# A change to a kernel

A Trainium2 kernel in raw Bass. Each change is traced through the code before it is run; then its result is given, and at the end why.

## The inputs

From the reference program:

~~~python
kernel_name = 'mk_cond_resid_d2_seqx_r4_3362b5'
~~~

The reference program's inputs, by name, type and shape:

~~~text
x: float32 [32, 64, 1024]
itok_B_8_3872: int32 [32]
itok_B_3_7: int32 [32]
L0_cond_log_dt: float32 [64]
L0_cond_C: float32 [64, 64, 2]
L0_cond_log_A_real: float32 [64, 64]
L0_cond_A_imag: float32 [64, 64]
L0_cond_D: float32 [64]
L1_cond_weight: float32 [8, 1024, 1024]
~~~

## The kernel

This version passes the check below. Parts that the changes do not touch are left out, as marked.

~~~python
import math
from contextlib import ExitStack
import concourse.bass as bass
from concourse import mybir
class Chain:
    def __init__(self, engine, semaphore):
        self.engine, self.semaphore, self.base, self.n = engine, semaphore, 0, 0
    def turn(self, base):
        self.base, self.n = base, 0
    def mark(self, instruction):
        self.n += 1
        instruction.then_inc(self.semaphore, 1)
    def link(self, instruction):
        self.mark(instruction)
        self.engine.wait_ge(self.semaphore, self.base + self.n)
def ssm_conv_then_adapter_kernel(nc, x_in, control_in, params_in, w_in, out):
    f32, f32r, f16, i32 = mybir.dt.float32, mybir.dt.float32r, mybir.dt.float16, mybir.dt.int32
    ALU = mybir.AluOpType
    ACT = mybir.ActivationFunctionType
    AX = mybir.AxisListType.X
    P = 128
    B, H, L = out.shape
    N = P // 2
    NA = w_in.shape[0]
    NB = L // P
    COL = NB * B
    GH = 8
    NG = H // GH
    NPAIR = GH // 2
    S = 32
    KROW = L + P
    COPIES = 4
    RUN = P // COPIES
    Q = 4
    CQ = NB // Q
    SLOTS = (B + NA) // 2
    SURE = B // 2
    POS = 2 * (SLOTS + 1)
    FIELDS = 8
    F_B0, F_B1, F_FIRST, F_ADAPTER, F_TWO, F_ACTIVE, F_NUMBER, F_ODD = range(FIELDS)
    EARLY_QUARTERS = (2, 5)
    WARM_START, WARM_MIDDLE = 26, 12
    PEEL = 4
    HALF = L // 2
    MAG_PARTS = ((0, 2 * GH), (2 * GH, H - 2 * GH))
    INV_2PI = 1.0 / (2.0 * math.pi)
    TWO_PI_HI = 6.28125
    TWO_PI_LO = 2.0 * math.pi - TWO_PI_HI
    PI_BELOW = 3.141592
# ... lines 50 to 53 left out
    with ctx:
        def sem(name):
            return ctx.enter_context(nc.semaphore(name))
        def tile(where, name, shape, dt=f32):
            return where.enter_context(nc.sbuf_tensor(name, shape, dt))
# ... lines 59 to 69 left out
        with ExitStack() as early:
# ... lines 71 to 73 left out
            scratch = tile(early, "scratch", [P, 10 * H])
            magnitude = tile(early, "magnitude", [P, NPAIR, 2 * COL])
            tile(early, "rest_of_lower_quarters_of_w_lo", [P, NB // 2 * L - GH * S - GH - P - 10 * H - NPAIR * 2 * COL])
            x16 = tile(early, "x16", [P, 2, 2, GH * COL], f16)
        w_lo = tile(ctx, "w_lo", [P, NB, L], f32r)
# ... lines 79 to 87 left out
            ctl = tile(early, "ctl", [P, 1024])
        w_raw = tile(ctx, "w_raw", [P, NB, L])
        def raw(s, q):
            if isinstance(s, int) and s == 0 and q < 2:
                return w_raw_early[:, CQ * (1 - q):CQ * (2 - q), :]
            return w_raw[:, CQ * q:CQ * (q + 1), :]
        with ExitStack() as early:
            strips = tile(early, "strips", [P, NPAIR, 2, L])
            mid = tile(early, "mid", [P, 2, 2, COL])
            small = tile(early, "small", [P, 38 * H])
# ... lines 98 to 102 left out
        def small_tile(n, dt=f32, parts=P):
            v = small[0:parts, taken[0]:taken[0] + n]
            taken[0] += n
            assert taken[0] <= 38 * H
            return v if dt == f32 else v.bitcast(dt)
# ... lines 108 to 137 left out
        x_exponent = small_tile(2, i32)
        x_sums = small_tile(NPAIR)
        x_bound = small_tile(1)
        power = small_tile(2 * S)
# ... lines 142 to 144 left out
        t_iota = small_tile(NB)
        least_adapter = small_tile(1, i32, 1)
        at = [0]
        def ctl_tile(n, dt=f32, parts=B):
            v = ctl[0:parts, at[0]:at[0] + n]
            at[0] += n
            assert at[0] <= 1024
            return v if dt == f32 else v.bitcast(dt)
        control = ctl_tile(2 * B + 1, i32, P)
        lens_i, ids_i = control[:, 0:B], control[0:B, B:2 * B + 1]
        lens = ctl_tile(B, parts=P)
        ids = ctl_tile(B + 1)
        wrap = ctl_tile(B + 1)
        own = ids[:, B:B + 1]
        below = ctl_tile(B)
        same = ctl_tile(B)
        rank = ctl_tile(1)
        iota_a = ctl_tile(NA)
        is_a = ctl_tile(NA * B)
        count = ctl_tile(NA)
        pairs_i = ctl_tile(NA, i32)
        less = ctl_tile(NA)
        before = ctl_tile(1)
        pos = ctl_tile(1)
        iota_pos = ctl_tile(POS)
        match = ctl_tile(POS)
        values = ctl_tile(3)
        row = ctl_tile(7 * POS)[0:1, :].rearrange("p (f n) -> p f n", f=7)
        banks = [ctx.enter_context(nc.psum_tensor(f"bank{i}", [P, 512], f32)) for i in range(8)]
        conv_ps = banks[0:NPAIR]
        k_ps = banks[4]
        table_ps = banks[5]
        k_bound_ps, x_bound_ps = banks[6][:, 0:H], banks[7][:, 0:NPAIR]
        slot_ps = [[banks[0], banks[1]], [banks[2], banks[3]]]
        k_dram = nc.dram_tensor("k_padded", [H, COPIES, KROW], f32, kind="Internal")
        k_rows = k_dram[:, :, P:KROW].rearrange("(g h) q (a b) -> g q a h b", g=NG, a=S)
        def strip_source(h):
            return bass.AP(tensor=k_dram, offset=h * COPIES * KROW + P, ap=[[KROW - RUN, COPIES], [-1, RUN], [1, L]])
# ... lines 183 to 187 left out
        dve_step, pool_step = sem("dve_step"), sem("pool_step")
# ... lines 189 to 193 left out
        coef_ready = sem("coef_ready")
        least_ready, slots_placed = sem("least_ready"), sem("slots_placed")
        table_rows, table_ready = sem("table_rows"), sem("table_ready")
        angle_step = sem("angle_step")
        angle_ready, sine_ready = sem("angle_ready"), sem("sine_ready")
# ... lines 199 to 208 left out
        zeros_ready, zeros_stored = sem("zeros_ready"), sem("zeros_stored")
        strip_in = [[sem(f"strip_in{k}_{e}") for e in range(2)] for k in range(NPAIR)]
        conv_done = sem("conv_done")
        masked = sem("masked")
# ... lines 213 to 222 left out
        NCONST = 17
        block = ctx.enter_context(nc.Block())
        def field(engine, s, f, top):
            return engine.value_load(table[0:1, bass.ds(s * FIELDS + f, 1)], min_val=0, max_val=top)
        def slot_loop(engine, body):
            for s in range(1, PEEL):
                body(s, s % 2, s // 2)
            with engine.Fori(PEEL // 2, SURE // 2) as t:
                for par in range(2):
                    body(2 * t + par, par, t)
            with engine.Fori(SURE // 2, SLOTS // 2) as t:
                for par in range(2):
                    active = field(engine, 2 * t + par, F_ACTIVE, 1)
                    with engine.If(active == 1):
                        body(2 * t + par, par, t)
        def last_slot(engine, body):
            but_two = engine.value_load(table[0:1, SLOTS * FIELDS + F_NUMBER:SLOTS * FIELDS + F_NUMBER + 1],
                                  min_val=SURE - 2, max_val=SLOTS - 2)
            odd = field(engine, SLOTS, F_ODD, 1)
            with engine.If(odd == 1):
                body(but_two, 0)
            with engine.Else():
                body(but_two, 1)
        @block.sync
        def _(sp):
            sp.dma_start(params, params_in).then_inc(params_loaded, 16)
            sp.dma_start(control, control_in).then_inc(control_loaded, 16)
            for g in range(NG):
                sp.dma_start(z_group[:, g, :], x_in[g]).then_inc(x_arrived[g % 2], 16)
                if g > 0:
                    sp.wait_ge(x_arrived[(g - 1) % 2], 16 * ((g - 1) // 2 + 1))
                    sp.sem_inc(x_loaded, 1)
            sp.wait_ge(x_arrived[(NG - 1) % 2], 16 * (NG // 2))
            sp.sem_inc(x_loaded, 1)
            def load_strips(g, k):
                if g > 0:
                    sp.wait_ge(conv_done, (g - 1) * NPAIR + k + 1)
                for e in range(2):
                    sp.dma_start(strips[:, k, e, :], strip_source(g * GH + 2 * k + e)).then_inc(strip_in[k][e], 16)
            def load_weights(s, adapter, q):
                if not (isinstance(s, int) and s == 0):
                    sp.wait_ge(w_lo_ready, Q * (s - 1) + q + 1)
                sp.dma_start(raw(s, q).rearrange("p c n -> p (c n)"),
                             w_in[bass.ds(adapter, 1), q].rearrange("o p n -> (o p) n")
                             ).then_inc(raw_in[q], 16)
            sp.wait_ge(zeros_stored, 16)
            for g in range(NG - 1):
                sp.wait_ge(k_stored, 16 * COPIES * (g + 1))
                for k in range(NPAIR):
                    load_strips(g, k)
                if g in EARLY_QUARTERS:
                    if g == EARLY_QUARTERS[0]:
                        sp.wait_ge(least_ready, 1)
                        first_adapter = sp.value_load(least_adapter[0:1, 0:1], min_val=0, max_val=NA - 1)
                    load_weights(0, first_adapter, EARLY_QUARTERS.index(g))
            sp.wait_ge(k_stored, 16 * COPIES * NG)
            for k in range(NPAIR):
                load_strips(NG - 1, k)
            for q in (2, 3):
                load_weights(0, first_adapter, q)
            sp.wait_ge(table_ready, 1)
            def weights_ahead(s):
                first = field(sp, s, F_FIRST, 1)
                adapter = field(sp, s, F_ADAPTER, NA - 1)
                with sp.If(first == 1):
                    for q in range(Q):
                        load_weights(s, adapter, q)
                with sp.Else():
                    for q in range(Q):
                        sp.wait_ge(raw_in[q], 16 * s)
                        sp.sem_inc(raw_in[q], 16)
            def store_slot(s, par):
                b0 = field(sp, s, F_B0, B - 1)
                b1 = field(sp, s, F_B1, B - 1)
                two = field(sp, s, F_TWO, 1)
                sp.wait_ge(out_act, s + 1)
                sp.wait_ge(out_dve, s + 1)
                sp.dma_start(out[bass.ds(b0, 1)].rearrange("o h n -> (o h) n"),
                             o_tile[0:H, par, :]).then_inc(stored[par], 16)
                sp.dma_start(out[bass.ds(b1, 1)].rearrange("o h n -> (o h) n"),
                             o_tile[H:P, par, :], cond=two == 1).then_inc(stored[par], 16)
            def slot(s, par, t):
                weights_ahead(s + 1)
                store_slot(s - 1, 1 - par)
            def finish_last(m, par):
                store_slot(m + 1, par)
                for parity, value in ((par, 16 * (m + 3 - par)), (1 - par, 16 * (m + 1 + par))):
                    sp.wait_ge(stored[parity], value)
                    sp.sem_inc(all_stored, 1)
            weights_ahead(1)
            slot_loop(sp, slot)
            last_slot(sp, finish_last)
            sp.wait_ge(all_stored, 2)
        @block.gpsimd
        def _(pool):
            chain = Chain(pool, pool_step)
            constant = Chain(pool, consts)
            constant.link(nc.gpsimd.memset(quarter[0:N, :], 0.25))
            constant.link(nc.gpsimd.memset(quarter[N:P, :], 0.0))
            constant.link(nc.gpsimd.memset(halfpi[0:N, :], math.pi / 2))
            constant.link(nc.gpsimd.memset(halfpi[N:P, :], 0.0))
            constant.link(nc.gpsimd.memset(sign[0:N, :], 2.0))
            constant.link(nc.gpsimd.memset(lowest[0:N, :], -PI_BELOW - math.pi / 2))
            constant.link(nc.gpsimd.memset(lowest[N:P, :], -PI_BELOW))
            constant.link(nc.gpsimd.memset(highest[0:N, :], PI_BELOW - math.pi / 2))
            constant.link(nc.gpsimd.memset(highest[N:P, :], PI_BELOW))
# ... lines 329 to 332 left out
            constant.link(nc.gpsimd.iota(t_iota, [[P, NB]], base=0, channel_multiplier=1, **exact))
            constant.link(nc.gpsimd.iota(iota_a, [[1, NA]], base=0, channel_multiplier=0, **exact))
            constant.link(nc.gpsimd.iota(iota_pos, [[1, POS]], base=0, channel_multiplier=0, **exact))
            constant.link(nc.gpsimd.iota(values[:, 1:2], [[1, 1]], base=0, channel_multiplier=1, **exact))
            constant.link(nc.gpsimd.memset(ones[:, :], 1.0))
            chain.link(nc.gpsimd.memset(corner, 0.0))
            chain.link(nc.gpsimd.memset(corner[0:1, 0:1], 1.0))
            chain.link(nc.gpsimd.memset(below, 1.0))
            chain.link(nc.gpsimd.affine_select(out=below, in_=below, compare_op=ALU.is_gt, fill=0.0,
                                               base=0, pattern=[[-1, B]], channel_multiplier=1))
            chain.link(nc.gpsimd.memset(ident[:, :], 1.0))
            chain.link(nc.gpsimd.affine_select(out=ident[:, :], in_=ident[:, :], compare_op=ALU.is_equal, fill=0.0,
                                               base=0, pattern=[[-1, P]], channel_multiplier=1))
            constant.link(nc.gpsimd.memset(values[:, 0:1], 1.0))
            pool.wait_ge(dre_ready, 1)
            for h, n in MAG_PARTS:
                nc.gpsimd.tensor_tensor(mag[:, :, h:h + n, :],
                                        dre[:, h:h + n].unsqueeze(1).unsqueeze(3).to_broadcast([P, 2, n, S]),
                                        power.rearrange("p (e s) -> p e s", e=2).unsqueeze(2).to_broadcast([P, 2, n, S]),
                                        ALU.mult).then_inc(e_ready, 1)
            pool.wait_ge(params_loaded, 16)
# ... lines 354 to 356 left out
            PER = 2
            def left_factor(g):
# ... lines 359 to 363 left out
                chain.link(nc.gpsimd.tensor_tensor(left[:, :, :], factor[:, 0, :, :],
                                                   alpha[:, bass.ds(g * GH, GH)].unsqueeze(2).to_broadcast([P, GH, S]),
                                                   ALU.mult))
                pool.wait_ge(swap_ready, 2 * (g + 1))
                chain.link(nc.gpsimd.tensor_tensor(swapped[:, :, :], swapped[:, :, :],
                                                   beta[:, bass.ds(g * GH, GH)].unsqueeze(2).to_broadcast([P, GH, S]),
                                                   ALU.mult))
                nc.gpsimd.tensor_tensor(left[:, :, :], left[:, :, :], swapped[:, :, :], ALU.add).then_inc(left_ready, 1)
            def add_masked(g, pairs=range(NPAIR)):
                pool.wait_ge(x_loaded, g + 1)
                for k in pairs:
                    n = g * NPAIR + k
                    pool.wait_ge(masked, 2 * (n + 1))
                    nc.gpsimd.tensor_tensor(z_pair[:, bass.ds(n, 1)].rearrange("p o e n -> p (o e n)"),
                                            z_pair[:, bass.ds(n, 1)].rearrange("p o e n -> p (o e n)"),
                                            mid[:, k % 2, :, :].rearrange("p e n -> p (e n)"), ALU.add).then_inc(added, 1)
# ... lines 380 to 388 left out
            def add_identity(s, quarters=range(Q)):
                for q in quarters:
                    pool.wait_ge(raw_in[q], 16 * (s + 1))
                    for c in range(CQ * q, CQ * (q + 1)):
                        diagonal = raw(s, q)[:, c - CQ * q, c * P:(c + 1) * P]
                        nc.gpsimd.tensor_tensor(diagonal, diagonal,
                                                ident[:, :], ALU.add).then_inc(diag_ready, 1)
# ... lines 396 to 400 left out
            def slot(s):
                first = field(pool, s, F_FIRST, 1)
                with pool.If(first == 1):
                    add_identity(s)
                with pool.Else():
                    pool.wait_ge(diag_ready, NB * s)
                    pool.sem_inc(diag_ready, NB)
            pool.wait_ge(table_ready, 1)
            with pool.Fori(1, SLOTS) as s:
                slot(s)
        @block.scalar
        def _(act):
            def magnitudes(part):
                act.wait_ge(e_ready, part + 1)
                h, n = MAG_PARTS[part]
                nc.scalar.activation(mag[:, :, h:h + n, :], mag[:, :, h:h + n, :], ACT.Exp).then_inc(mag_ready, 1)
# ... lines 417 to 419 left out
            def sines(g):
                act.wait_ge(angle_ready, g + 1)
                if not (isinstance(g, int) and g == 0):
                    act.wait_ge(factor_ready, g)
                nc.scalar.activation(sine[:, :, :, :].rearrange("p e h s -> p (e h s)"),
                                     phase[:, :, :, :].rearrange("p e h s -> p (e h s)"),
                                     ACT.Sin, bias=halfpi).then_inc(sine_ready, 1)
            def exchange(g):
                act.wait_ge(factor_ready, g + 1)
                if not (isinstance(g, int) and g == 0):
                    act.wait_ge(left_ready, g)
                nc.scalar.copy(swapped[0:N, :, :], factor[N:P, 0, :, :]).then_inc(swap_ready, 1)
                nc.scalar.copy(swapped[N:P, :, :], factor[0:N, 0, :, :]).then_inc(swap_ready, 1)
            def k_high(g):
                act.wait_ge(k_scaled_ready, g + 1)
                if not (isinstance(g, int) and g == 0):
                    act.wait_ge(k_stored, 16 * COPIES * g)
                nc.scalar.copy(k_tile[:, :, :, 0], k_scaled[:, :, :]).then_inc(k_hi_ready, 1)
            def store_k(g):
                act.wait_ge(k_out, g + 1)
                for q in range(COPIES):
                    act.dma_start(k_rows[bass.ds(g, 1), q].rearrange("o a h b -> (o a) h b"),
                                  k_tile[:, :, :, :].rearrange("a h b two -> a h (b two)").bitcast(f32)
                                  ).then_inc(k_stored, 16)
            def sum_x(g):
                act.wait_ge(x_loaded, g + 1)
                if not (isinstance(g, int) and g == 0):
                    act.wait_ge(x_bound_summed, g)
                for k in range(NPAIR):
                    nc.scalar.activation(magnitude[:, k, :], z_pair[:, bass.ds(g * NPAIR + k, 1)].rearrange("p o e n -> p (o e n)"),
                                         ACT.Abs, accum_out=x_sums[:, k:k + 1]).then_inc(x_sums_ready, 1)
            def x_high(g):
                act.wait_ge(x_scale_ready, g + 1)
                if not (isinstance(g, int) and g < 2):
                    act.wait_ge(conv_done, (g - 1) * NPAIR)
                nc.scalar.activation(x16[:, bass.ds(g % 2, 1), 0, :].rearrange("p o n -> p (o n)"),
                                     z_group[:, bass.ds(g, 1), :].rearrange("p o n -> p (o n)"), ACT.Copy,
                                     scale=x_scale[:, bass.ds(g, 1)]).then_inc(x_hi_ready, 1)
# ... lines 458 to 492 left out
            def split_high(s, quarters=range(Q)):
                for q in quarters:
                    act.wait_ge(diag_ready, NB * s + CQ * (q + 1))
                    if not (isinstance(s, int) and s == 0):
                        act.wait_ge(w_used, Q * (s - 1) + q + 1)
                    elif q >= 2:
                        act.wait_ge(w_lo_ready, Q - q)
                    cs = slice(CQ * q, CQ * (q + 1))
                    nc.scalar.copy(w_hi[:, cs, :].rearrange("p c n -> p (c n)"),
                                   raw(s, q).rearrange("p c n -> p (c n)")).then_inc(w_hi_ready, 1)
            def high_parts(b, par, channels, done):
                for j in range(2):
                    nc.scalar.copy(z_hi[:, par, :, j * H + channels.start:j * H + channels.stop],
                                   z_hcb[:, :, channels, bass.ds(b[j], 1)].rearrange("p c h o -> p c (h o)")
                                   ).then_inc(done, 1)
            def gather_high(s, par):
                b = [field(act, s, f, B - 1) for f in (F_B0, F_B1)]
                if not (isinstance(s, int) and s < 2):
                    act.wait_ge(w_used, Q * (s - 1))
                high_parts(b, par, slice(0, H), z_hi_ready)
            def finish(s, par, t):
                act.wait_ge(w_used, Q * (s + 1))
                if not (isinstance(t, int) and t == 0):
                    act.wait_ge(stored[par], 32 * t)
                nc.scalar.copy(o_tile[:, par, 0:HALF], slot_ps[par][0][:, :]).then_inc(out_act, 1)
            def slot(s, par, t):
                gather_high(s, par)
                first = field(act, s, F_FIRST, 1)
                with act.If(first == 1):
                    split_high(s)
                with act.Else():
                    act.wait_ge(w_hi_ready, Q * s)
                    act.sem_inc(w_hi_ready, Q)
                finish(s - 1, 1 - par, t - 1 + par)
            def finish_last(m, par):
                act.wait_ge(w_used, Q * (m + 2))
                act.wait_ge(stored[par], 16 * (m + (1 - par)))
                nc.scalar.copy(o_tile[:, par, 0:HALF], slot_ps[par][0][:, :]).then_inc(out_act, 1)
            split_high(0, [0, 1])
            act.wait_ge(table_ready, 1)
            first_slot = [field(act, 0, f, B - 1) for f in (F_B0, F_B1)]
            act.wait_ge(added, (NG - 1) * NPAIR)
            act.wait_ge(conv_done, (NG - 1) * NPAIR + 2)
            high_parts(first_slot, 0, slice(0, H - GH), early_hi_ready)
            act.wait_ge(added, NG * NPAIR - 1)
            act.wait_ge(added_last, 1)
            high_parts(first_slot, 0, slice(H - GH, H), z_hi_ready)
# ... lines 540 to 543 left out
        def _(dve):
# ... lines 545 to 549 left out
            def expm1_parts(x, n):
                k, r, e = kint[:, 0:n], rest[:, 0:n], expm[:, 0:n]
                link(v.tensor_scalar(x, x, -87.0, 88.0, ALU.max, ALU.min))
                link(v.tensor_scalar(k, x, LOG2E, None, ALU.mult))
                link(v.scalar_tensor_tensor(r, k, -LN2_HI, x, ALU.mult, ALU.add))
                link(v.scalar_tensor_tensor(r, k, -LN2_LO, r, ALU.mult, ALU.add))
                link(v.tensor_scalar(e, r, 1.0 / math.factorial(7), None, ALU.mult))
                for d in range(6, 0, -1):
                    link(v.scalar_tensor_tensor(e, e, 1.0 / math.factorial(d), r, ALU.add, ALU.mult))
                link(v.tensor_scalar(scale2[:, 0:n], k, 127.0, float(1 << 23), ALU.add, ALU.mult))
            def reduce_angle(r, k, x, quarters, limits, last, link=link):
                if quarters is None:
                    link(v.tensor_scalar(k, x, INV_2PI, None, ALU.mult))
                else:
                    link(v.tensor_scalar(k, x, INV_2PI, quarters, ALU.mult, ALU.add))
                link(v.scalar_tensor_tensor(x, k, -TWO_PI_HI, x, ALU.mult, ALU.add))
                link(v.scalar_tensor_tensor(r, k, -TWO_PI_LO, x, ALU.mult, ALU.add))
                last(v.tensor_scalar(r, r, *limits, ALU.max, ALU.min))
            v.memset(mid[0:H, 0, :, :], 0.0).then_inc(zeros_ready, 1)
            dve.wait_ge(params_loaded, 16)
# ... lines 570 to 573 left out
            chain.mark(v.tensor_copy(phase_dim, dim))
            link(v.tensor_scalar(ang2[:, H:2 * H], dim, 0.5, None, ALU.mult))
            reduce_angle(angle2, kint, ang2, None, (-PI_BELOW, PI_BELOW), lambda i: i.then_inc(angles2, 1))
            dve.wait_ge(consts, NCONST + 1)
            def angles(g):
                steps.turn(4 * g)
                if not (isinstance(g, int) and g == 0):
                    dve.wait_ge(sine_ready, g)
                steps.link(v.tensor_tensor(phase[:, :, :, :],
                                     phase_dim[:, bass.ds(g * GH, GH)].unsqueeze(1).unsqueeze(3).to_broadcast([P, 2, GH, S]),
                                     power.rearrange("p (e s) -> p e s", e=2).unsqueeze(2).to_broadcast([P, 2, GH, S]),
                                     ALU.mult))
                flat = [a[:, :, :, :].rearrange("p e h s -> p (e h s)") for a in (phase, turns, phase)]
                reduce_angle(*flat, quarter, (lowest, highest), lambda i: i.then_inc(angle_ready, 1), steps.link)
            def factors(g):
                dve.wait_ge(sine_ready, g + 1)
                dve.wait_ge(mag_ready, 1 if isinstance(g, int) and g < 2 else 2)
                if not (isinstance(g, int) and g == 0):
                    dve.wait_ge(k_made, g)
                v.tensor_tensor(factor[:, :, :, :], sine[:, :, :, :], mag[:, :, bass.ds(g * GH, GH), :],
                                ALU.mult).then_inc(factor_ready, 1)
            def k_scaled_out(g):
                dve.wait_ge(k_made, g + 1)
                if not (isinstance(g, int) and g == 0):
                    dve.wait_ge(k_hi_ready, g)
                v.tensor_tensor(k_scaled[:, :, :], k_ps[0:S, 0:GH * S].rearrange("a (h b) -> a h b", h=GH),
                                k_scale[0:S, bass.ds(g * GH, GH)].unsqueeze(2).to_broadcast([S, GH, S]),
                                ALU.mult).then_inc(k_scaled_ready, 1)
            def k_low(g):
                dve.wait_ge(k_scaled_ready, g + 1)
                dve.wait_ge(k_hi_ready, g + 1)
                v.tensor_tensor(k_tile[:, :, :, 1], k_scaled[:, :, :], k_tile[:, :, :, 0], ALU.subtract
                                ).then_inc(k_out, 1)
            def powers_of_two(bound, exponent_, negated, scale, inverse, link):
                link(v.tensor_scalar(exponent_, bound.bitcast(i32), 2.0 ** -23, -0.25, ALU.mult, ALU.add))
                link(v.tensor_scalar(negated, exponent_, 18.0, -2.0 ** 23, ALU.max, ALU.mult))
                v.tensor_scalar(scale, negated, 1.0, 268.0 * 2.0 ** 23, ALU.mult, ALU.add)
                link(v.tensor_scalar(inverse, negated, -1.0, -14.0 * 2.0 ** 23, ALU.mult, ALU.add))
            def x_scales(g):
                scale_chain.turn(4 * g)
                dve.wait_ge(x_bound_summed, g + 1)
                one = bass.ds(g, 1)
                scale_chain.link(v.tensor_reduce(x_bound, x_bound_ps, AX, ALU.max))
                powers_of_two(x_bound, x_exponent[:, 0:1], x_exponent[:, 1:2], x_scale_i[:, one], x_inverse_i[:, one],
                              scale_chain.link)
                v.tensor_scalar(xk_inverse[:, bass.ds(g * GH, GH)], k_inverse[:, bass.ds(g * GH, GH)],
                                x_inverse[:, one], None, ALU.mult).then_inc(x_scale_ready, 1)
            def x_low(g):
                dve.wait_ge(x_hi_ready, g + 1)
                buffer = x16[:, bass.ds(g % 2, 1), :, :].rearrange("p o e n -> p (o e) n")
                v.scalar_tensor_tensor(buffer[:, 1, :], z_group[:, bass.ds(g, 1), :].rearrange("p o n -> p (o n)"),
                                       x_scale[:, bass.ds(g, 1)], buffer[:, 0, :],
                                       ALU.mult, ALU.subtract).then_inc(x_lo_ready, 1)
            def mask_pair(g, k):
                n = g * NPAIR + k
                dve.wait_ge(conv_done, n + 1)
                if not (isinstance(n, int) and n < 2):
                    dve.wait_ge(added, n - 1)
                dve.wait_ge(x_scale_ready, g + 1)
                for e in range(2):
                    v.scalar_tensor_tensor(mid[:, k % 2, e, :], conv_ps[k][:, e * COL:(e + 1) * COL],
                                           xk_inverse[:, bass.ds(2 * n + e, 1)],
                                           mask[:, :, :].rearrange("p c b -> p (c b)"),
                                           ALU.mult, ALU.mult).then_inc(masked, 1)
            angles(0)
            def halves(t):
                return t.rearrange("p (e h) -> p e h", e=2)
            def both(t):
                return t.unsqueeze(1).to_broadcast([P, 2, H])
            c_ri2, product2, crossed2 = (halves(t) for t in (c_ri, product, crossed))
            chain.mark(v.tensor_scalar(dre_clamped, dre, 1.0, None, ALU.mult))
            chain.mark(v.tensor_tensor(product[:, 0:H], ea, ea, ALU.mult))
            link(v.tensor_tensor(product[:, H:2 * H], a_im, a_im, ALU.mult))
            link(v.tensor_tensor(inverse, product[:, 0:H], product[:, H:2 * H], ALU.add))
            link(v.reciprocal(inverse, inverse))
            chain.mark(v.tensor_tensor(product2, c_ri2, both(ea), ALU.mult))
            link(v.tensor_tensor(crossed2, c_ri2, both(a_im), ALU.mult))
            chain.mark(v.tensor_tensor(c_over_a[:, 0:H], crossed[:, H:2 * H], product[:, 0:H], ALU.subtract))
            link(v.scalar_tensor_tensor(c_over_a[:, H:2 * H], crossed[:, 0:H], -1.0, product[:, H:2 * H],
                                        ALU.mult, ALU.subtract))
            link(v.tensor_tensor(halves(c_over_a), halves(c_over_a), both(inverse), ALU.mult))
            chain.mark(v.tensor_scalar(signed, c_over_a, sign, None, ALU.mult))
            chain.mark(v.tensor_scalar(turned[:, 0:H], c_over_a[:, H:2 * H], -2.0, None, ALU.mult))
            chain.mark(v.tensor_scalar(turned[:, H:2 * H], c_over_a[:, 0:H], -2.0, None, ALU.mult))
            expm1_parts(dre_clamped, H)
            e, sc = expm[:, 0:H], scale2f[:, 0:H]
            link(v.tensor_tensor(e, e, sc, ALU.mult))
            link(v.scalar_tensor_tensor(e, sc, -1.0, e, ALU.add, ALU.add))
            dve.wait_ge(sin2_ready, 1)
            half_sin, full_sin = sin2[:, H:2 * H], sin2[:, 0:H]
            chain.mark(v.scalar_tensor_tensor(e_ri[:, H:2 * H], e, 1.0, full_sin, ALU.add, ALU.mult))
            link(v.scalar_tensor_tensor(product[:, 0:H], half_sin, -2.0, half_sin, ALU.mult, ALU.mult))
            link(v.scalar_tensor_tensor(product[:, 0:H], e, 1.0, product[:, 0:H], ALU.add, ALU.mult))
            link(v.tensor_tensor(e_ri[:, 0:H], e, product[:, 0:H], ALU.add))
            chain.mark(v.tensor_tensor(product, e_ri, signed, ALU.mult))
            link(v.tensor_tensor(crossed, e_ri, turned, ALU.mult))
            v.tensor_tensor(alpha, product[:, 0:H], product[:, H:2 * H], ALU.subtract).then_inc(coef_ready, 1)
            v.tensor_tensor(beta, crossed[:, 0:H], crossed[:, H:2 * H], ALU.add).then_inc(coef_ready, 1)
            factors(0)
            dve.wait_ge(coef_ready, 2)
            bound = c_over_a[:, 0:H]
            chain.mark(v.scalar_tensor_tensor(product, alpha_beta, -1.0, alpha_beta, ALU.mult, ALU.max))
            link(v.scalar_tensor_tensor(crossed[:, 0:H], d_row, -1.0, d_row, ALU.mult, ALU.max))
            link(v.tensor_tensor(product[:, 0:H], product[:, 0:H], product[:, H:2 * H], ALU.add))
            v.scalar_tensor_tensor(bound, crossed[:, 0:H], 1.0 / P, product[:, 0:H], ALU.mult, ALU.add
                                   ).then_inc(bound_ready, 1)
            dve.wait_ge(k_bound_summed, 1)
            powers_of_two(k_bound_ps, kint[:, 0:H], kint[:, H:2 * H], k_scale_i, k_inverse_i, link)
            x_scales(0)
            k_scaled_out(0)
            k_low(0)
            angles(1)
            x_low(0)
            factors(1)
            dve.wait_ge(control_loaded, 16)
            link(v.tensor_copy(lens, lens_i))
            link(v.tensor_tensor(mask[:, :, :], lens.unsqueeze(1).to_broadcast([P, NB, B]),
                                 t_iota.unsqueeze(2).to_broadcast([P, NB, B]), ALU.is_gt))
            angles(2)
            link(v.tensor_scalar(wrap, ids_i, 0.0, float(NA), ALU.is_lt, ALU.mult))
            link(v.tensor_tensor(ids, ids_i, wrap, ALU.add))
            link(v.tensor_scalar(ids, ids, 0.0, NA - 1.0, ALU.max, ALU.min))
            v.tensor_reduce(least_adapter, ids[0:1, 0:B], AX, ALU.min).then_inc(least_ready, 1)
            link(v.tensor_scalar(same, ids[:, 0:B], own, None, ALU.is_equal))
            link(v.tensor_tensor(same, same, below, ALU.mult))
            link(v.reduce_sum(rank, same, AX))
            is_a3 = is_a.rearrange("p (a b) -> p a b", a=NA)
            link(v.tensor_tensor(is_a3, ids[:, 0:B].unsqueeze(1).to_broadcast([B, NA, B]),
                                 iota_a.unsqueeze(2).to_broadcast([B, NA, B]), ALU.is_equal))
            link(v.reduce_sum(count, is_a3, AX))
            link(v.tensor_scalar(pairs_i, count, 0.5, 0.25, ALU.mult, ALU.add))
            link(v.tensor_scalar(less, iota_a, own, None, ALU.is_lt))
            link(v.tensor_tensor(less, less, pairs_i, ALU.mult))
            link(v.reduce_sum(before, less, AX))
            link(v.scalar_tensor_tensor(pos, before, 2.0, rank, ALU.mult, ALU.add))
            link(v.tensor_scalar(match, iota_pos, pos, None, ALU.is_equal))
            v.tensor_copy(values[:, 2:3], own).then_inc(slots_placed, 1)
            k_scaled_out(1)
            factors(2)
            k_low(1)
            x_scales(1)
            dve.wait_ge(zeros_stored, 16)
            def turn(g):
                if not (isinstance(g, int) and g == 1):
                    factors(g + 2)
                mask_pair(g - 1, NPAIR - 1)
                mask_pair(g, 0)
                x_low(g + 1)
                k_scaled_out(g + 2)
                mask_pair(g, 1)
                k_low(g + 2)
                if not (isinstance(g, int) and g == NG - 3):
                    angles(g + 3)
                x_scales(g + 2)
                mask_pair(g, 2)
            mask_pair(0, 0)
            angles(3)
            x_low(1)
            mask_pair(0, 1)
            mask_pair(0, 2)
            factors(3)
            k_scaled_out(2)
            k_low(2)
            x_scales(2)
            turn(1)
            with dve.Fori(2, NG - 3) as g:
                turn(g)
            turn(NG - 3)
            dve.wait_ge(table_rows, 1)
            link(v.tensor_copy(row[0:1, 0:3, :], table_ps[0:1, 0:3 * POS].rearrange("p (f n) -> p f n", f=3)))
            there, batch, adapter = (row[0:1, f, :].rearrange("p (s j) -> p j s", j=2) for f in range(3))
            ns = SLOTS + 1
            out_t = table[0:1, :].rearrange("p (s f) -> p f s", f=FIELDS)
            change, fill = row[0:1, 3, 0:ns], row[0:1, 4, 0:ns]
            number, odd = row[0:1, 5, 0:1], row[0:1, 6, 0:1]
            link(v.memset(table[0:1, :], 0))
            link(v.memset(change, 1.0))
            link(v.tensor_tensor(change[:, 1:ns], adapter[:, 0, 1:ns], adapter[:, 0, 0:ns - 1], ALU.not_equal))
            link(v.tensor_scalar(fill, there[:, 1, :], -1.0, 1.0, ALU.mult, ALU.add))
            link(v.tensor_tensor(fill, fill, batch[:, 0, :], ALU.mult))
            link(v.reduce_sum(number, there[:, 0, :], AX))
            link(v.tensor_copy(out_t[:, F_B0, :], batch[:, 0, :]))
            link(v.tensor_tensor(out_t[:, F_B1, :], batch[:, 1, :], fill, ALU.add))
            link(v.tensor_tensor(out_t[:, F_FIRST, :], change, there[:, 0, :], ALU.mult))
            link(v.tensor_copy(out_t[:, F_ADAPTER, :], adapter[:, 0, :]))
            link(v.tensor_copy(out_t[:, F_TWO, :], there[:, 1, :]))
            link(v.tensor_copy(out_t[:, F_ACTIVE, :], there[:, 0, :]))
            link(v.tensor_scalar(out_t[:, F_NUMBER, ns - 1:ns], number, -2.0, None, ALU.add))
            link(v.tensor_scalar(out_t[:, F_ODD, ns - 1:ns], number, 0.5, -0.25, ALU.mult, ALU.add))
            link(v.tensor_copy(odd, out_t[:, F_ODD, ns - 1:ns]))
            link(v.scalar_tensor_tensor(out_t[:, F_ODD, ns - 1:ns], odd, -2.0, number, ALU.mult, ALU.add))
            v.memset(table[0:1, 6:7], 0).then_inc(table_ready, 1)
            mask_pair(NG - 3, NPAIR - 1)
            x_low(NG - 1)
            def split_low(s, q):
                dve.wait_ge(w_hi_ready, Q * s + q + 1)
                cs = slice(CQ * q, CQ * (q + 1))
                v.tensor_tensor(w_lo[:, cs, :], raw(s, q), w_hi[:, cs, :].bitcast(f32),
                                ALU.subtract).then_inc(w_lo_ready, 1)
            def low_parts(b, par, channels, done):
                for j in range(2):
                    v.tensor_tensor(z_lo[:, par, :, j * H + channels.start:j * H + channels.stop],
                                    z_hcb[:, :, channels, bass.ds(b[j], 1)].rearrange("p c h o -> p c (h o)"),
                                    z_hi[:, par, :, j * H + channels.start:j * H + channels.stop].bitcast(f32),
                                    ALU.subtract).then_inc(done, 1)
            def gather_low(s, par):
                b = [field(dve, s, f, B - 1) for f in (F_B0, F_B1)]
                dve.wait_ge(z_hi_ready, 2 * (s + 1))
                low_parts(b, par, slice(0, H), z_lo_ready)
            def finish(s, par, t):
                dve.wait_ge(w_used, Q * (s + 1))
                if not (isinstance(t, int) and t == 0):
                    dve.wait_ge(stored[par], 32 * t)
                v.tensor_copy(o_tile[:, par, HALF:L], slot_ps[par][1][:, :]).then_inc(out_dve, 1)
            def slot(s, par, t):
                gather_low(s, par)
                first = field(dve, s, F_FIRST, 1)
                with dve.If(first == 1):
                    for q in range(Q):
                        split_low(s, q)
                with dve.Else():
                    dve.wait_ge(w_lo_ready, Q * s)
                    dve.sem_inc(w_lo_ready, Q)
                finish(s - 1, 1 - par, t - 1 + par)
            def finish_last(m, par):
                dve.wait_ge(w_used, Q * (m + 2))
                dve.wait_ge(stored[par], 16 * (m + (1 - par)))
                v.tensor_copy(o_tile[:, par, HALF:L], slot_ps[par][1][:, :]).then_inc(out_dve, 1)
            for k in range(3):
                mask_pair(NG - 2, k)
            split_low(0, 0)
            mask_pair(NG - 2, 3)
            split_low(0, 1)
            mask_pair(NG - 1, 0)
            mask_pair(NG - 1, 1)
            first_slot = [field(dve, 0, f, B - 1) for f in (F_B0, F_B1)]
            dve.wait_ge(early_hi_ready, 2)
            low_parts(first_slot, 0, slice(0, H - GH), early_lo_ready)
            mask_pair(NG - 1, 2)
            mask_pair(NG - 1, NPAIR - 1)
            dve.wait_ge(masked, 2 * NG * NPAIR)
            dve.wait_ge(x_loaded, NG)
            last_pair = z_pair[:, H // 2 - 1, :, :].rearrange("p e n -> p (e n)")
            v.tensor_tensor(last_pair, last_pair, mid[:, (NPAIR - 1) % 2, :, :].rearrange("p e n -> p (e n)"),
                            ALU.add).then_inc(added_last, 1)
            dve.wait_ge(z_hi_ready, 2)
            low_parts(first_slot, 0, slice(H - GH, H), z_lo_ready)
            for q in (2, 3):
                split_low(0, q)
            slot_loop(dve, slot)
            last_slot(dve, finish_last)
        @block.tensor
        def _(pe):
            mm = nc.tensor.matmul
            def k_rows_made(g):
                pe.wait_ge(left_ready, g + 1)
                pe.wait_ge(skip_ready, g + 1)
                if not (isinstance(g, int) and g == 0):
                    pe.wait_ge(k_scaled_ready, g)
                for i in range(GH):
                    mm(k_ps[0:S, i * S:(i + 1) * S], left[:, i, :], factor[:, 1, i, :], start=(i == 0), stop=False)
                last = mm(k_ps[0:S, 0:GH * S].rearrange("a (h b) -> a h b", b=S)[:, :, 0], corner, skip_row[:, :],
                          start=False, stop=True)
                last.then_inc(k_made, 1)
            def convolve(g, k):
                if k == 0:
                    pe.wait_ge(x_lo_ready, g + 1)
                if not (isinstance(g, int) and g == 0):
                    pe.wait_ge(masked, 2 * ((g - 1) * NPAIR + k + 1))
                for e in range(2):
                    pe.wait_ge(strip_in[k][e], 16 * (g + 1))
                    col = (2 * k + e) * COL
                    for d in range(NB):
                        for k_part, x_part in ((0, 0), (0, 1), (1, 0)):
                            last = mm(conv_ps[k][:, e * COL + d * B:(e + 1) * COL], strips16[:, k, e, k_part, d, :],
                                      x16[:, bass.ds(g % 2, 1), x_part, col:col + (NB - d) * B].rearrange("p o n -> p (o n)"),
                                      start=(d == 0 and k_part == x_part), stop=(d == NB - 1 and k_part == 1))
                last.then_inc(conv_done, 1)
            def sum_x_bound(g):
                pe.wait_ge(x_sums_ready, NPAIR * (g + 1))
                if not (isinstance(g, int) and g == 0):
                    pe.wait_ge(x_scale_ready, g)
                mm(x_bound_ps, ones[:, :], x_sums, start=True, stop=True).then_inc(x_bound_summed, 1)
            pe.wait_ge(consts, NCONST + 1)
            sum_x_bound(0)
            pe.wait_ge(bound_ready, 1)
            mm(k_bound_ps, ones[:, :], c_over_a[:, 0:H], start=True, stop=True).then_inc(k_bound_summed, 1)
            k_rows_made(0)
            for _ in range(WARM_START):
                mm(banks[5][:, 0:P], ones[:, :], ones[:, :], start=True, stop=True)
            convolve(0, 0)
            k_rows_made(1)
            sum_x_bound(1)
            convolve(0, 1)
            convolve(0, 2)
            k_rows_made(2)
            convolve(0, 3)
            sum_x_bound(2)
            with pe.Fori(1, NG - 2) as g:
                convolve(g, 0)
                convolve(g, 1)
                k_rows_made(g + 2)
                convolve(g, 2)
                sum_x_bound(g + 2)
                convolve(g, 3)
            pe.wait_ge(slots_placed, 1)
            for f in range(3):
                last = mm(table_ps[0:1, f * POS:(f + 1) * POS], values[:, f:f + 1], match, start=True, stop=True)
            last.then_inc(table_rows, 1)
            for g in (NG - 2, NG - 1):
                for k in range(NPAIR):
                    convolve(g, k)
            def slot(s, par, t):
                pe.wait_ge(z_lo_ready, 2 * (s + 1))
                if not (isinstance(s, int) and s < 2):
                    pe.wait_ge(out_act, s - 1)
                    pe.wait_ge(out_dve, s - 1)
                for q in range(Q):
                    pe.wait_ge(w_lo_ready, Q * s + q + 1)
                    for c in range(CQ * q, CQ * (q + 1)):
                        for left_, right in ((z_hi, w_hi), (z_hi, w_lo), (z_lo, w_hi)):
                            for half in range(2):
                                last = mm(slot_ps[par][half][:, :], left_[:, par, c, :],
                                          right[:, c, half * HALF:(half + 1) * HALF],
                                          start=(c == 0 and left_ is z_hi and right is w_hi),
                                          stop=(c == NB - 1 and left_ is z_lo))
                    last.then_inc(w_used, 1)
            pe.wait_ge(w_hi_ready, 1)
            pe.wait_ge(table_ready, 1)
            for _ in range(WARM_MIDDLE):
                mm(banks[5][:, :], w_hi[:, 0, 0:P], w_hi[:, 0, 0:HALF], start=True, stop=True)
            pe.wait_ge(masked, 2 * NG * NPAIR)
            pe.wait_ge(early_lo_ready, 2)
            slot(0, 0, 0)
            slot_loop(pe, slot)
def kernel(**inputs):
    import numpy as np
    import concourse.bacc as bacc
    from concourse import mybir as mb
    from concourse.bass_utils import run_bass_kernel_spmd
    x = np.asarray(inputs["x"])
    B, H, L = x.shape
    P, GH, Q = 128, 8, 4
    NB = L // P
    ids, lens = np.asarray(inputs["itok_B_3_7"]), np.asarray(inputs["itok_B_8_3872"])
    log_dt, log_a, a_imag, c, d = (np.asarray(inputs["L0_cond_" + name])
                                   for name in ("log_dt", "log_A_real", "A_imag", "C", "D"))
    w = np.asarray(inputs["L1_cond_weight"])
    NA = w.shape[0]
    arrays = {
        "x": x.reshape(B, H // GH, GH, NB, P).transpose(1, 4, 2, 3, 0).reshape(H // GH, P, GH * NB * B),
        "control": np.concatenate([np.tile(lens, (P, 1)), np.tile(ids, (P, 1)), np.tile(ids, P // B)[:, None]], 1),
        "params": np.concatenate([np.tile(log_dt, (P, 1)), *(np.tile(m.T, (2, 1)) for m in (log_a, a_imag, c[..., 0], c[..., 1])),
                                  np.tile(d, (P, 1))], 1),
        "w": w.reshape(NA, L, Q, NB // Q, P).transpose(0, 2, 4, 3, 1).reshape(NA, Q, P, NB // Q * L),
    }
    arrays = {k: np.ascontiguousarray(v) for k, v in arrays.items()}
    nc = bacc.Bacc("TRN2", target_bir_lowering=False, num_devices=1)
    args = [nc.dram_tensor(f"in_{k}", v.shape, mb.dt.from_np(v.dtype), kind="ExternalInput").ap() for k, v in arrays.items()]
    out = nc.dram_tensor("out", (B, H, L), mb.dt.float32, kind="ExternalOutput").ap()
# ... lines 934 to 936 left out
~~~

## The check

Each version is built for the chip and then run in the instruction-level simulator with its race detector on. The run must end, and the outputs must be finite and agree with the reference within bounds. A version can fail by a data race, a semaphore race, a deadlock, NaN or inf, wrong values, a read of memory that it has not written, or a refusal by the build. The simulator fills memory that was never written with NaN and refuses most reads of bytes that still belong to an earlier tile.

## Change 1, to the kernel above

~~~diff
--- before.py
+++ after.py
@@ -278,9 +278,9 @@
             sp.wait_ge(k_stored, 16 * COPIES * NG)
             for k in range(NPAIR):
                 load_strips(NG - 1, k)
+            sp.wait_ge(table_ready, 1)
             for q in (2, 3):
                 load_weights(0, first_adapter, q)
-            sp.wait_ge(table_ready, 1)
             def weights_ahead(s):
                 first = field(sp, s, F_FIRST, 1)
                 adapter = field(sp, s, F_ADAPTER, NA - 1)
@@ -690,24 +690,6 @@
             link(v.tensor_tensor(mask[:, :, :], lens.unsqueeze(1).to_broadcast([P, NB, B]),
                                  t_iota.unsqueeze(2).to_broadcast([P, NB, B]), ALU.is_gt))
             angles(2)
-            link(v.tensor_scalar(wrap, ids_i, 0.0, float(NA), ALU.is_lt, ALU.mult))
-            link(v.tensor_tensor(ids, ids_i, wrap, ALU.add))
-            link(v.tensor_scalar(ids, ids, 0.0, NA - 1.0, ALU.max, ALU.min))
-            v.tensor_reduce(least_adapter, ids[0:1, 0:B], AX, ALU.min).then_inc(least_ready, 1)
-            link(v.tensor_scalar(same, ids[:, 0:B], own, None, ALU.is_equal))
-            link(v.tensor_tensor(same, same, below, ALU.mult))
-            link(v.reduce_sum(rank, same, AX))
-            is_a3 = is_a.rearrange("p (a b) -> p a b", a=NA)
-            link(v.tensor_tensor(is_a3, ids[:, 0:B].unsqueeze(1).to_broadcast([B, NA, B]),
-                                 iota_a.unsqueeze(2).to_broadcast([B, NA, B]), ALU.is_equal))
-            link(v.reduce_sum(count, is_a3, AX))
-            link(v.tensor_scalar(pairs_i, count, 0.5, 0.25, ALU.mult, ALU.add))
-            link(v.tensor_scalar(less, iota_a, own, None, ALU.is_lt))
-            link(v.tensor_tensor(less, less, pairs_i, ALU.mult))
-            link(v.reduce_sum(before, less, AX))
-            link(v.scalar_tensor_tensor(pos, before, 2.0, rank, ALU.mult, ALU.add))
-            link(v.tensor_scalar(match, iota_pos, pos, None, ALU.is_equal))
-            v.tensor_copy(values[:, 2:3], own).then_inc(slots_placed, 1)
             k_scaled_out(1)
             factors(2)
             k_low(1)
@@ -736,9 +718,30 @@
             k_low(2)
             x_scales(2)
             turn(1)
+            link(v.tensor_scalar(wrap, ids_i, 0.0, float(NA), ALU.is_lt, ALU.mult))
+            link(v.tensor_tensor(ids, ids_i, wrap, ALU.add))
+            link(v.tensor_scalar(ids, ids, 0.0, NA - 1.0, ALU.max, ALU.min))
+            v.tensor_reduce(least_adapter, ids[0:1, 0:B], AX, ALU.min).then_inc(least_ready, 1)
             with dve.Fori(2, NG - 3) as g:
                 turn(g)
             turn(NG - 3)
+            mask_pair(NG - 3, NPAIR - 1)
+            x_low(NG - 1)
+            link(v.tensor_scalar(same, ids[:, 0:B], own, None, ALU.is_equal))
+            link(v.tensor_tensor(same, same, below, ALU.mult))
+            link(v.reduce_sum(rank, same, AX))
+            is_a3 = is_a.rearrange("p (a b) -> p a b", a=NA)
+            link(v.tensor_tensor(is_a3, ids[:, 0:B].unsqueeze(1).to_broadcast([B, NA, B]),
+                                 iota_a.unsqueeze(2).to_broadcast([B, NA, B]), ALU.is_equal))
+            link(v.reduce_sum(count, is_a3, AX))
+            link(v.tensor_scalar(pairs_i, count, 0.5, 0.25, ALU.mult, ALU.add))
+            link(v.tensor_scalar(less, iota_a, own, None, ALU.is_lt))
+            link(v.tensor_tensor(less, less, pairs_i, ALU.mult))
+            link(v.reduce_sum(before, less, AX))
+            link(v.scalar_tensor_tensor(pos, before, 2.0, rank, ALU.mult, ALU.add))
+            link(v.tensor_scalar(match, iota_pos, pos, None, ALU.is_equal))
+            v.tensor_copy(values[:, 2:3], own).then_inc(slots_placed, 1)
+            mask_pair(NG - 2, 0)
             dve.wait_ge(table_rows, 1)
             link(v.tensor_copy(row[0:1, 0:3, :], table_ps[0:1, 0:3 * POS].rearrange("p (f n) -> p f n", f=3)))
             there, batch, adapter = (row[0:1, f, :].rearrange("p (s j) -> p j s", j=2) for f in range(3))
@@ -763,8 +766,6 @@
             link(v.tensor_copy(odd, out_t[:, F_ODD, ns - 1:ns]))
             link(v.scalar_tensor_tensor(out_t[:, F_ODD, ns - 1:ns], odd, -2.0, number, ALU.mult, ALU.add))
             v.memset(table[0:1, 6:7], 0).then_inc(table_ready, 1)
-            mask_pair(NG - 3, NPAIR - 1)
-            x_low(NG - 1)
             def split_low(s, q):
                 dve.wait_ge(w_hi_ready, Q * s + q + 1)
                 cs = slice(CQ * q, CQ * (q + 1))
@@ -799,7 +800,7 @@
                 dve.wait_ge(w_used, Q * (m + 2))
                 dve.wait_ge(stored[par], 16 * (m + (1 - par)))
                 v.tensor_copy(o_tile[:, par, HALF:L], slot_ps[par][1][:, :]).then_inc(out_dve, 1)
-            for k in range(3):
+            for k in (1, 2):
                 mask_pair(NG - 2, k)
             split_low(0, 0)
             mask_pair(NG - 2, 3)
@@ -876,13 +877,15 @@
                 convolve(g, 2)
                 sum_x_bound(g + 2)
                 convolve(g, 3)
+            convolve(NG - 2, 0)
             pe.wait_ge(slots_placed, 1)
             for f in range(3):
                 last = mm(table_ps[0:1, f * POS:(f + 1) * POS], values[:, f:f + 1], match, start=True, stop=True)
             last.then_inc(table_rows, 1)
-            for g in (NG - 2, NG - 1):
-                for k in range(NPAIR):
-                    convolve(g, k)
+            for k in range(1, NPAIR):
+                convolve(NG - 2, k)
+            for k in range(NPAIR):
+                convolve(NG - 1, k)
             def slot(s, par, t):
                 pe.wait_ge(z_lo_ready, 2 * (s + 1))
                 if not (isinstance(s, int) and s < 2):
~~~

### Trace

1. Hunks in order.
 - sync: `sp.wait_ge(table_ready, 1)` goes above the loads of `raw(0, 2)` and `raw(0, 3)`.
 - DVE: the ids/rank chain leaves its place after `angles(2)`. It touches `ctl`, `least_adapter`, `least_ready`, `slots_placed`.
 - DVE: four of its instructions return after `turn(1)`. The rest return after `turn(NG - 3)`, behind `mask_pair(NG - 3, NPAIR - 1)` and `x_low(NG - 1)`; `mask_pair(NG - 2, 0)` then precedes the table section.
 - DVE: the old sites of those calls go, and the later loop becomes `(1, 2)`.
 - PE: `convolve(NG - 2, 0)` precedes the table matmuls into bank 5; the other convolutions follow.

2. Sizes. `o_tile[0:H` and `o_tile[H:P` give H=64, so NG=8, NPAIR=4. `HALF` fills a 512 bank, so L=1024 and NB=8. DVE's Fori covers g=2..4, then `turn(5)`; PE's covers 1..5.

3. Does the late `least_ready` stop sync in a cycle? At g=2 sync first issues strips 2, needing conv_done 5..8, then waits for least_ready. DVE reaches it after `turn(1)`. That turn needs conv_done up to 7, k_made 4 (PE, g=1, after `convolve(1, 1)`) and x_bound_summed 4 (after `convolve(1, 2)`). None needs strips 2. `convolve(1, 3)` needs masked 8, from `mask_pair(0, 3)` at the head of `turn(1)`. Sync therefore proceeds.

4. Tail on DVE. `mask_pair(5, 3)` is n=23: conv_done 24, added 22, x_scale_ready 6. `convolve(5, 3)` gives 24 in PE's last trip. `x_low(7)` needs x_hi_ready 8; `x_high(7)` needs x_scale_ready 8, given by `x_scales(7)` in `turn(5)`, and conv_done 24. That wait also frees buffer 1 of `x16` from `convolve(5, ...)`.

5. Does the table handshake close on itself? `mask_pair(6, 0)` is n=24: conv_done 25, added 23, x_scale_ready 7. `convolve(6, 0)` now comes before PE's wait for `slots_placed`. It needs x_lo_ready 7 (`x_low(6)` in `turn(5)`), masked 2*(20+1)=42 (`mask_pair(5, 0)`) and strips 6, which sync issues before any table wait. DVE raises slots_placed before waiting for conv_done 25, and PE raises conv_done before waiting for slots_placed. Then table_rows, then table_ready. The order is linear.

6. Sync's moved wait: strips 7 are issued first, needing conv_done 25..28. `convolve(6, 3)` needs masked 48, already given by `mask_pair(5, 3)`. Nothing before table_ready needs quarters 2 and 3 in printed code. Pool's tail order and part of ACT's are left out; add 23 needs masks only through n=22.

7. Are `ctl` bytes overwritten before their later use? `ctl` sits in an early stack just before `w_raw`, so `w_raw` probably covers it. Formerly conv_done 28 implied masked 48, which followed the table section on DVE. That implication is lost, since `mask_pair(5, 3)` moved ahead. The moved wait replaces it: `row` reads end in linked instructions before the final memset raises table_ready, and PE's reads of `match` and `values` precede table_rows.

8. What of quarters 0 and 1, loaded at g=2 and 5 into `w_raw_early`, while `ids` is still live? The allocation line is left out. `split_high` makes quarters 2 and 3 of `w_hi` wait for w_lo_ready 2 and 1, matching `w_raw_early` under the upper half of `w_hi`. The original also ran `same`, `is_a` and later `row` in `ctl` after the first load could issue. The printed lines point away from an overlap there.

9. Chains. `link` counts statically on dve_step. The Fori body uses `steps` and `scale_chain` with `turn`, so three links between `turn(1)` and the loop keep the count. Each dependent read still follows a completed link, which matters because the Trainium skill's Vector page says DRAIN does not make a same-engine read-after-write safe. `values[:, 2:3]` raises slots_placed on itself, after `match` is linked.

10. PSUM. The table goes to bank 5 while `mask_pair(6, 0)` reads bank 0; `convolve(6, 1)` writes bank 1. The PSUM page puts collisions within a bank and quadrant, so these are disjoint. `convolve(7, 0)` waits for masked 50, the moved mask. `WARM_MIDDLE` rewrites bank 5 only after table_ready.

11. Every pair is masked once: 23, 24, then 25, 26, 27, then 28..31. `mid[:, 0]` at n=24 is free once added is 23, and `mid[:, 1]` at n=23 once it is 22.

12. Forecast: a pass. The riskiest access is the load of quarters 2 and 3 over `ctl`, closed by the moved `sp.wait_ge(table_ready, 1)`. The remaining doubt is the unseen allocation and pool tail.

Verdict before the run: it passes the check (chance of passing: 88 in 100).

### Result

The version passed the check.

## Why change 1 passed

A near version failed with a data race:

~~~text
RaceCondition: Single-core race (core 0)
WRITE(w_raw) without proper synchronization with prior op READ(ctl) which is DVE instruction #263, but this WRITE is only synchronized with DVE instructions through #251. The current op is SDMA packets on HWDGE queue of SP (qSPDynamicHW) engines 0,1,2,3,4,5,6,7,8,9,10,11,12,13,14,15 (#77 on engine 0).
Prior Instruction I-3252 : DVE TensorTensor wait:S[dve_step]>=83 out=[dt.int32@table_set+2:[[168, 1], [8, 21]]] in=[dt.float32@ctl_set+731:[[1024, 1], [1, 21]], dt.float32@ctl_set+605:[[1024, 1], [2, 21]]] op=AluOpType.mult  update:S[dve_step]++1
[cut]
~~~

From that version to this one:

~~~diff
--- before.py
+++ after.py
@@ -279,7 +279,7 @@
             for k in range(NPAIR):
                 load_strips(NG - 1, k)
+            sp.wait_ge(table_ready, 1)
             for q in (2, 3):
                 load_weights(0, first_adapter, q)
-            sp.wait_ge(table_ready, 1)
             def weights_ahead(s):
                 first = field(sp, s, F_FIRST, 1)
~~~

The place most easily broken is the memory that `ctl` shares with `w_raw`. `ctl` belongs to an `early` stack and `w_raw` is allocated right after it; the message confirms the overlap, a `WRITE(w_raw)` against a `READ(ctl)`.

The change moves `mask_pair(NG - 3, NPAIR - 1)` ahead of the table section. Before, the loads of quarters 2 and 3 were covered indirectly: they follow `load_strips(NG - 1, k)`, whose last wait is conv_done 28; `convolve(NG - 2, 3)` waits for masked 48, and DVE raised that only after the table was built. Now masked 48 comes before the table work, so conv_done no longer implies that `row` has been read.

`sp.wait_ge(table_ready, 1)` above `for q in (2, 3)` restores the order. The final `memset` that raises `table_ready` follows linked instructions, so all reads of `row` have completed.

The near version has that wait below the loads. There the SP queue's DMA was synchronized with DVE only through #251, while DVE #263, I-3252, still read `ctl`. It is the multiply of `change` and `there` into `F_FIRST`. The rule, that a DMA must be synchronized with the compute instructions that read the bytes it overwrites, comes from the message and the code.

The trace in hindsight. Step 7 decided it: the lost masked 48 implication and the moved wait that replaces it. The near version's message confirms its "probably covers it". Recounted, 48 is 2*24 and conv_done 28 is (7-1)*4+3+1; the values 25, 42 and 50 in steps 5 and 10 hold too. One step is false in part: step 8 says that the original ran `same` and `is_a` after the first load could issue. At g=2 that load follows `load_strips(2, 3)`, which waits for conv_done 8; `convolve(1, 3)` needs masked 8, and DVE raised that in `turn(1)`, behind the whole chain. Of the three that step 8 names, only `row` was used in `ctl` after that load could issue, so step 8's comparison holds for `row` alone of them.

Step 8 rested on the left-out allocation of `w_raw_early`, and step 5 on left-out pool and ACT lines; step 2 derived its sizes. The pass settles these for the simulator: no deadlock and no overlap reported there. Chip not run.

To carry over. When a consumer is moved ahead of other work on its engine, check whether a later DMA into reused memory relied on that consumer's semaphore to cover the work now behind it, and look for a direct wait on the last reader.
